# A change to a kernel

A Trainium2 kernel in raw Bass. Each change is traced through the code before it is run; then its result is given, and at the end why.

## The inputs

From the reference program:

~~~python
kernel_name = 'mk_audio_tower_d2_tok_audfeat512_r4_c654dd'
~~~

The reference program's inputs, by name, type and shape:

~~~text
x: float32 [16, 256, 64]
L0_tok_W: float32 [128, 320]
L0_tok_b: float32 [128]
L0_tok_gamma: float32 [128]
L0_tok_beta: float32 [128]
L0_attn_Wq: float32 [128, 128]
L0_attn_Wk: float32 [128, 128]
L0_attn_Wv: float32 [128, 128]
L0_attn_Wo: float32 [128, 128]
L0_attn_lq1: float32 [8]
L0_attn_lk1: float32 [8]
L0_attn_lq2: float32 [8]
L0_attn_lk2: float32 [8]
L0_attn_subln_w: float32 [16]
L0_attn_n1_w: float32 [128]
L0_attn_n1_b: float32 [128]
L0_attn_n2_w: float32 [128]
L0_attn_n2_b: float32 [128]
L0_attn_mln1_w: float32 [128]
L0_attn_mln1_b: float32 [128]
L0_attn_mW1: float32 [512, 128]
L0_attn_mb1: float32 [512]
L0_attn_mln2_w: float32 [512]
L0_attn_mln2_b: float32 [512]
L0_attn_mW2: float32 [128, 512]
L0_attn_mb2: float32 [128]
L0_ffn_ln1_g: float32 [128]
L0_ffn_ln1_b: float32 [128]
L0_ffn_wq: float32 [128, 128]
L0_ffn_wk: float32 [128, 128]
L0_ffn_wv: float32 [128, 128]
L0_ffn_wo: float32 [128, 128]
L0_ffn_ln2_g: float32 [128]
L0_ffn_ln2_b: float32 [128]
L0_ffn_wr: float32 [128, 64]
L0_ffn_w1: float32 [64, 128, 512]
L0_ffn_b1: float32 [64, 512]
L0_ffn_w2: float32 [64, 512, 128]
L0_ffn_b2: float32 [64, 128]
L1_attn_Wl: float32 [16, 128, 128]
L1_attn_bl: float32 [16, 128]
L1_attn_Wq: float32 [16, 128, 32]
L1_attn_Wk: float32 [16, 128, 32]
L1_attn_Wv: float32 [16, 128, 32]
L1_attn_Wo: float32 [128, 512]
L1_attn_bo: float32 [128]
L1_ffn_gate_w: float32 [128, 16]
L1_ffn_gate_b: float32 [16]
L1_ffn_w1: float32 [16, 128, 256]
L1_ffn_b1: float32 [16, 256]
L1_ffn_w2: float32 [16, 256, 128]
L1_ffn_b2: float32 [16, 128]
L1_ffn_gamma: float32 [16, 128]
L1_ffn_beta: float32 [16, 128]
~~~

## The kernel

This version passes the check below. Parts that the changes do not touch are left out, as marked.

~~~python
import numpy as np
import concourse.bass as bass
from concourse import mybir
from contextlib import ExitStack
F32 = mybir.dt.float32
BF16 = mybir.dt.bfloat16
U32 = mybir.dt.uint32
I32 = mybir.dt.int32
ALU = mybir.AluOpType
ACT = mybir.ActivationFunctionType
AX = mybir.AxisListType
P = 128
BATCH, FRAMES, CH = 16, 256, 64
CONTEXT = 5
SEQ = FRAMES - (CONTEXT - 1)
WIN = CONTEXT * CH
D = 128
TOK = SEQ // 2
TILES = 4
PAIR = TILES * TOK
ROUNDS = BATCH // 2
N_TOKENS = BATCH * SEQ
EPS = 1e-5
H0, HD0 = 16, 8
V0, VD0 = 8, 16
LAMBDA_INIT = 0.8 - 0.6 * float(np.exp(-0.3 * 0))
MLP = 512
H1, HD1 = 8, 16
E0, F0 = 64, 512
TOP = 2
CAP = 2 * (N_TOKENS * TOP // E0)
H2, HD2 = 16, 32
E1, F1 = 16, 256
EXPERTS_A_ROUND = 2
C_ROUNDS = E0 // EXPERTS_A_ROUND
DROPPED = 1 << 15
MASKED = -1e30
NC_F = MLP // P
ZERO_ROWS = 16
assert CAP == SEQ and LAMBDA_INIT > 0
PHASE_ROUNDS = {"S": 1, "A": ROUNDS, "B": ROUNDS, "C": C_ROUNDS, "D": ROUNDS}
class Signal:
    def __init__(self, sem, growth):
        self.sem, self.growth, self.start = sem, growth, {}
        total = 0
        for phase, rounds in PHASE_ROUNDS.items():
            self.start[phase] = total
            total += rounds * growth.get(phase, 0)
    def value(self, phase, i, n):
        base = self.start[phase] + n
        return i * self.growth.get(phase, 0) + base
def build(nc, T, out):
    with ExitStack() as ctx:
        build_in(nc, T, out, ctx)
def build_in(nc, T, out, ctx):
    def sb(name, shape, dt=F32):
        return ctx.enter_context(nc.sbuf_tensor(name, shape, dt))
    def part(of, at, shape):
        size = int(np.prod(shape[1:]))
        ap = of[0:shape[0], at:at + size]
        if len(shape) == 2:
            return ap
        names = "abc"[:len(shape) - 1]
        return ap.rearrange(f"p ({' '.join(names)}) -> p {' '.join(names)}", **dict(zip(names, shape[1:])))
    def parts(of, at, *shapes):
        found = []
        for shape in shapes:
            found.append(part(of, at, shape))
            at += int(np.prod(shape[1:]))
        assert at <= of.shape[1], at
        return found
    def signal(name, **growth):
        return Signal(ctx.enter_context(nc.semaphore(name)), growth)
    slot_x = nc.dram_tensor("slot_x", [E0 * CAP, D], F32, kind="Internal").ap()
    slot_y = nc.dram_tensor("slot_y", [E0 * CAP, D], F32, kind="Internal").ap()
    psS = [ctx.enter_context(nc.psum_tensor(f"psS{j}", [P, 512], F32)) for j in range(4)]
    psT = [ctx.enter_context(nc.psum_tensor(f"psT{j}", [P, 512], F32)) for j in range(2)]
    psO = ctx.enter_context(nc.psum_tensor("psO", [P, 512], F32))
    psG = ctx.enter_context(nc.psum_tensor("psG", [P, 512], F32))
    psPV = [psO, psG]
    LATE = 7232
    arena = sb("arena", [P, LATE + 2 * E1 * D])
    y_all = sb("y_all", [P, E1 * F1])
    ident = sb("ident", [P, P])
    before = sb("before", [P, P])
    ones = sb("ones", [P, P])
# ... lines 87 to 127 left out
    b1t = sb("b1t", [P, NC_F, E0])
# ... lines 129 to 146 left out
    bn_m = sb("bn_m", [P, 1])
    bn_c = sb("bn_c", [P, 1])
    hx_all = sb("hx_all", [TOK, ROUNDS * TILES * D])
    gates_all = sb("gates_all", [TOK, ROUNDS * TILES * TOP])
    slots_all = sb("slots_all", [TOK, ROUNDS * TILES * TOP], U32)
    hT = sb("hT", [P, PAIR])
    h = sb("h", [TOK, TILES, D])
    u = sb("u", [TOK, TILES, D])
    n_ = sb("n_", [TOK, TILES, D])
    m_ = sb("m_", [TOK, TILES, D])
    h1 = sb("h1", [TOK, TILES, D])
    xT = sb("xT", [P, PAIR])
    qT = sb("qT", [P, 4, PAIR])
    kT = sb("kT", [P, 4, PAIR])
    big, sq = qT, kT
    v17 = sb("v17", [TOK, TILES, 8, 17])
    head_rows = sb("head_rows", [P, 4])
    k_head = [sb(f"k_head{j}", [P, SEQ]) for j in range(4)]
    nmax = sb("nmax", [TOK, 4, 2])
# ... lines 166 to 191 left out
    pos_e = sb("pos_e", [TOK, TILES, E0])
    carry = sb("carry", [TOK, E0])
    pos_h = sb("pos_h", [TOK, TILES, TOP, E0])
    pos = sb("pos", [TOK, TILES * TOP])
    keep = sb("keep", [TOK, TILES * TOP])
    slot_f = sb("slot_f", [TOK, TILES * TOP])
    drop_f = sb("drop_f", [TOK, TILES * TOP])
    slot_s = sb("slot_s", [TOK, TILES * TOP])
    slot_l = sb("slot_l", [TOK, TILES * TOP])
    slot_u = sb("slot_u", [TOK, TILES * TOP], U32)
    x2 = sb("x2", [TOK, TILES, D])
    in_flight = [parts(arena, s * LATE // 2, [P, F0], [P, NC_F, D], [1, D], [TOK, 2, D], [P, CAP], [P, NC_F, CAP], [TOK, 2, D])
                 for s in range(2)]
    we1, we2, be2, xe, xeT, he, ye = zip(*in_flight)
    v33, gy, hm0, hm1, nrm0, nrm1, nrg, acc = parts(
        arena, 0, [TOK, TILES, H2, HD2 + 1], [TOK, TILES * TOP, D], [P, 2, PAIR], [P, 2, PAIR], [TOK, TILES, D],
        [TOK, TILES, D], [TOK, TILES, D], [TOK, TILES, D])
    hm, nrm = (hm0, hm1), (nrm0, nrm1)
    slot_c = sb("slot_c", [TOK, TILES * TOP], U32)
    gate_c = sb("gate_c", [TOK, TILES * TOP])
    hot1 = sb("hot1", [TOK, TILES, TOP, E1])
    comb2 = sb("comb2", [TOK, TILES, TOP, E1])
    comb = sb("comb", [TOK, TILES, E1])
# ... lines 215 to 221 left out
    LN_B, LN_D = 7, 2
    FM_B, FM_D = 6, 2
    HEADS_B, HEADS_D = 2 * (H0 + H1), 2 * H2
    loaded = signal("loaded", S=0)
    loaded_e = signal("loaded_e", S=0)
# ... lines 227 to 282 left out
    x2_ready = signal("x2_ready", B=1)
    route_psum = signal("route_psum", B=1)
    top_diff = signal("top_diff", B=1, D=1)
    top_exp = signal("top_exp", B=1, D=1)
    hot_ready = signal("hot_ready", B=1)
    rank_psum = signal("rank_psum", B=1)
    slots_ready = signal("slots_ready", B=1)
    scattered = signal("scattered", B=16 * TILES * TOP)
    N = EXPERTS_A_ROUND
    ew_in = [signal(f"ew_in{s}", C=16 * 4) for s in range(2)]
    xe_psum = signal("xe_psum", C=N)
    xe_T = signal("xe_T", C=N)
    eu_psum = signal("eu_psum", C=2 * N)
    eu_act = signal("eu_act", C=2 * N)
    ed_psum = [signal(f"ed_psum{s}", C=1) for s in range(2)]
    ye_ready = signal("ye_ready", C=N)
    ye_out = [signal(f"ye_out{s}", C=16) for s in range(2)]
    idx_ready = signal("idx_ready", D=1)
    gathered = signal("gathered", D=16 * TILES * TOP)
    cat_psum = signal("cat_psum", D=4)
    cat_T = signal("cat_T", D=4)
    gate_psum = signal("gate_psum", D=1)
    comb_ready = signal("comb_ready", D=1)
    combT_psum = signal("combT_psum", D=1)
    combT_ready = signal("combT_ready", D=1)
    beta_psum = signal("beta_psum", D=1)
# ... lines 309 to 322 left out
    def hold(eng, sig, phase, i, n):
        eng.wait_ge(sig.sem, sig.value(phase, i, n))
    def hold_apart(eng, sig, phase, i, n):
        name = str(eng.engine)
        if name not in due:
            due[name] = eng.alloc_register(f"due_{len(due)}")
        eng.reg_mov(due[name], sig.value(phase, i, n))
        eng.wait_ge(ready.sem, 1)
        eng.wait_ge(sig.sem, due[name])
    def bc(ap, axis, shape):
        return ap.unsqueeze(axis).broadcast_to(shape)
    tile = lambda t: slice(t * TOK, (t + 1) * TOK)
    def column(name):
        return T[name].rearrange("(p o) -> p o", o=1)
# ... lines 337 to 356 left out
    expert_loads = [
        (w1e[:, :, :], T["L1_ffn_w1"].rearrange("e d f -> d e f")),
        (w2e[:, :, :, :].rearrange("p e c d -> p (e c) d"), T["L1_ffn_w2"].rearrange("e (c p) d -> p (e c) d", p=P)),
        (gamma_b[:, :, :].rearrange("p e d -> p (e d)"), T["L1_ffn_gamma"].rearrange("e d -> (e d)").partition_broadcast(TOK)),
        (beta_e[:, :], T["L1_ffn_beta"]),
        (b2_row1[:, :, :].rearrange("o e d -> o (e d)"), T["L1_ffn_b2"].rearrange("(o e) d -> o (e d)", o=1)),
    ]
    def heads(ap, n, hd):
        return ap.rearrange("p (n d) -> p n d", d=hd)
# ... lines 366 to 378 left out
    RING = 4
    N_TURNS = len(turns)
# ... lines 381 to 383 left out
    def take_turned(eng, copy, phase, i, off, m, causal_):
        hold(eng, turned, phase, i, off + m + 1)
        if m >= 2:
            hold(eng, mixed, phase, i, off + m - 1)
        if causal_:
            copy(eng, probT[m % 2][:, 0:SEQ], psT[m % 2][0:TOK, 0:SEQ])
            copy(eng, probT[m % 2][:, SEQ + TOK:2 * SEQ], psT[m % 2][0:TOK, SEQ + TOK:2 * SEQ]).then_inc(taken[m % 2].sem, 1)
        else:
            copy(eng, probT[m % 2][:, :], psT[m % 2][0:TOK, 0:2 * SEQ]).then_inc(taken[m % 2].sem, 1)
    def gates(dve, v, phase, i, link):
        hold(dve, top_exp, phase, i, 1)
        link(phase, i, v.tensor_scalar(den[:, :], ex[:, :], 1.0, None, ALU.add))
        link(phase, i, v.reciprocal(gate[:, :, 0], den[:, :]))
        link(phase, i, v.tensor_tensor(gate[:, :, 1], ex[:, :], gate[:, :, 0], ALU.mult))
    CONSTS = 3 + 3 + 6 + 1 + 4 + 1
    CLEARS = E0 * CAP // (126 * ZERO_ROWS)
    block = ctx.enter_context(nc.Block())
    @block.sync
    def _(sp):
        for dst, src in loads:
            sp.dma_start(dst, src, allow_slow_non_contiguous=True).then_inc(loaded.sem, 16)
        sp.wait_ge(const_made.sem, CONSTS)
        rows = slot_x.rearrange("(n p r) d -> n p (r d)", p=126, r=ZERO_ROWS)
        for n in range(rows.shape[0]):
            sp.dma_start(rows[n], zero_t[:, :]).then_inc(cleared.sem, 16)
        with sp.Fori(0, ROUNDS) as i:
            hold_apart(sp, win_psum, "A", i, 0)
            for b in range(2):
                for half in range(2):
                    src = bass.AP(T["x"].tensor, (i * 2 + b) * (FRAMES * CH) + half * TOK * CH,
                                  [[CH, TOK], [1, WIN]])
                    sp.dma_start(xw[:, 2 * b + half, :], src).then_inc(win_in.sem, 16)
        sp.wait_ge(scattered.sem, scattered.value("C", 0, 0))
        sp.wait_ge(round_done.sem, round_done.value("C", 0, 0))
        for dst, src in expert_loads:
            sp.dma_start(dst, src, allow_slow_non_contiguous=True).then_inc(loaded_e.sem, 16)
        with sp.Fori(0, C_ROUNDS) as i:
            for s in range(2):
                e = i * 2 + s
                hold_apart(sp, ed_psum[s], "C", i, 0)
                sp.dma_start(xe[s][:, :, :], bass.AP(slot_x.tensor, e * (CAP * D), [[D, TOK], [TOK * D, 2], [1, D]])).then_inc(ew_in[s].sem, 16)
                sp.dma_start(we1[s][:, :], bass.AP(T["L0_ffn_w1"].tensor, e * (D * F0), [[F0, P], [1, F0]])).then_inc(ew_in[s].sem, 16)
                sp.dma_start(we2[s][:, :, :], bass.AP(T["L0_ffn_w2"].tensor, e * (D * F0), [[D, P], [P * D, NC_F], [1, D]])).then_inc(ew_in[s].sem, 16)
                sp.dma_start(be2[s][:, :], bass.AP(T["L0_ffn_b2"].tensor, e * D, [[D, 1], [1, D]])).then_inc(ew_in[s].sem, 16)
        with sp.Fori(0, ROUNDS) as i:
            hold_apart(sp, me_acc, "D", i, E1)
            sp.dma_start(bass.AP(out.tensor, i * (PAIR * D), [[D, TOK], [TOK * D, TILES], [1, D]]),
                         acc[:, :, :]).then_inc(stored.sem, 16)
        sp.wait_ge(stored.sem, 16 * ROUNDS)
    @block.gpsimd
    def _(pool):
        g = nc.gpsimd
        g.memset(ident[:, :], 0.0).then_inc(const_made.sem, 1)
        g.memset(before[:, :], 1.0).then_inc(const_made.sem, 1)
        g.memset(causal[:, :], 0.0).then_inc(const_made.sem, 1)
        pool.wait_ge(const_made.sem, 3)
        g.affine_select(out=ident[:, :], in_=ident[:, :], compare_op=ALU.not_equal, fill=1.0, base=0,
                        pattern=[[-1, P]], channel_multiplier=1).then_inc(const_made.sem, 1)
        g.affine_select(out=before[:, :], in_=before[:, :], compare_op=ALU.is_gt, fill=0.0, base=0,
                        pattern=[[1, P]], channel_multiplier=-1).then_inc(const_made.sem, 1)
        g.affine_select(out=causal[:, :], in_=causal[:, :], compare_op=ALU.is_ge, fill=MASKED, base=0,
                        pattern=[[-1, TOK]], channel_multiplier=1).then_inc(const_made.sem, 1)
        g.memset(ones[:, :], 1.0).then_inc(const_made.sem, 1)
        g.memset(frac[:, :], 1.0 / MLP).then_inc(const_made.sem, 1)
        g.memset(eps_t[:, :], EPS).then_inc(const_made.sem, 1)
        g.memset(mhalf[:, :], -0.5).then_inc(const_made.sem, 1)
        g.memset(zero_t[:, :], 0.0).then_inc(const_made.sem, 1)
        g.memset(carry[:, :], 0.0).then_inc(const_made.sem, 1)
        g.iota(iota_i[:, :], pattern=[[1, E0]], base=0, channel_multiplier=0).then_inc(const_made.sem, 1)
        for w in (wq0, wk0, wq1, wk1):
            g.memset(w[:, :, :], 0.0).then_inc(const_made.sem, 1)
        g.memset(v17[:, :, :, VD0:VD0 + 1], 1.0).then_inc(const_made.sem, 1)
        pool.wait_ge(bn_link.sem, 1)
        g.tensor_tensor(bn_e[:, :], bn_mv[:, 1:2], eps_t[:, 0:1], ALU.add).then_inc(bn_pool.sem, 1)
        pool.wait_ge(bn_pool.sem, 1)
        g.tensor_tensor(bn_r[:, :], bn_e[:, :], mhalf[:, 0:1], ALU.pow).then_inc(bn_pool.sem, 1)
        def rstd(phase, i, k, n, src, e_sig, mid, r_sig, dst, given):
            hold_apart(pool, given, phase, i, k + 1)
            g.tensor_tensor(mid, src, eps_t[0:TOK, 0:n], ALU.add).then_inc(e_sig.sem, 1)
            hold_apart(pool, e_sig, phase, i, k + 1)
            g.tensor_tensor(dst, mid, mhalf[0:TOK, 0:n], ALU.pow).then_inc(r_sig.sem, 1)
        def norm(phase, i, k):
            rstd(phase, i, k, TILES, ln_mv[:, :, 1], ln_eps, ln_e[:, :], ln_rstd, ln_r[:, :], ln_aggr)
        with pool.Fori(0, ROUNDS) as i:
# ... lines 468 to 473 left out
            for k in range(4, LN_B):
                norm("B", i, k)
            pool.wait_ge(cleared.sem, 16 * CLEARS)
            hold_apart(pool, slots_ready, "B", i, 1)
            for t in range(TILES):
                for k in range(TOP):
                    c = t * TOP + k
                    g.indirect_dma_start(out=slot_x, out_offset=bass.IndirectOffsetOnAxis(ap=slot_u[:, c:c + 1], axis=0),
                                         in_=x2[:, t, :], in_offset=None, bounds_check=E0 * CAP - 1,
                                         oob_is_err=False).then_inc(scattered.sem, 16)
        with pool.Fori(0, C_ROUNDS) as i:
            for s in range(2):
                hold_apart(pool, ye_ready, "C", i, s + 1)
                g.dma_start(bass.AP(slot_y.tensor, (i * 2 + s) * (CAP * D), [[D, TOK], [TOK * D, 2], [1, D]]),
                            ye[s][:, :, :]).then_inc(ye_out[s].sem, 16)
        for s in range(2):
            pool.wait_ge(ye_out[s].sem, 16 * C_ROUNDS)
        with pool.Fori(0, ROUNDS) as i:
            hold_apart(pool, idx_ready, "D", i, 1)
            for c in range(TILES * TOP):
                g.indirect_dma_start(out=gy[:, c, :], out_offset=None, in_=slot_y,
                                     in_offset=bass.IndirectOffsetOnAxis(ap=slot_c[:, c:c + 1], axis=0),
                                     bounds_check=E0 * CAP - 1, oob_is_err=False).then_inc(gathered.sem, 16)
            norm("D", i, 0)
            norm("D", i, 1)
            def scale(e):
                s = e % 2
                rstd("D", i, e, TILES, e_mv[s][:, :, 1], me_e, e_e[:, :], me_r, e_r[:, :], me_var)
                hold_apart(pool, me_r, "D", i, e + 1)
                g.tensor_tensor(e_s[s][:, :], e_r[:, :], comb[:, :, e], ALU.mult).then_inc(me_scale.sem, 1)
# ... lines 504 to 514 left out
    def _(act):
        a = nc.scalar
        act.wait_ge(prep_done.sem, STEP_VBB)
        a.activation(lam_e[:, :], lam_s[:, :], ACT.Exp).then_inc(prep_act.sem, 1)
        act.wait_ge(ready.sem, 1)
        with act.Fori(0, ROUNDS) as i:
            hold_apart(act, conv_psum, "A", i, 1)
            a.activation(y_all[:, bass.ds(i * PAIR, PAIR)], psG[:, 0:PAIR], ACT.Relu,
                         bias=colv["L0_tok_b"][:, :]).then_inc(y_ready.sem, 1)
        def feature_major(phase, i, k, weight, bias):
            hold(act, fm_psum, phase, i, k + 1)
            more = {}
            if weight is not None:
                more["scale"] = weight[:, :]
            if bias is not None:
                more["bias"] = bias[:, :]
            a.activation(xT[:, :], psG[:, 0:PAIR], ACT.Identity, **more).then_inc(fm_ready.sem, 1)
        def queries(phase, i, k, groups, scale, bias):
            for g in range(groups):
                hold(act, q_psum, phase, i, k + g + 1)
                more = {"bias": bias[:, g:g + 1]} if bias is not None else {}
                a.activation(qT[:, g, :], psS[g][:, 0:PAIR], ACT.Identity, scale=scale, **more).then_inc(q_ready.sem, 1)
        def attention(phase, i, off, steps, causal_):
            for m in range(steps + 1):
# ... lines 539 to 547 left out
                if m >= 1 and (m - 1) % 2 == 1:
                    take(act, phase, i, off, m - 1, causal_)
        def take_copy(eng, dst, src):
            return nc.scalar.copy(dst, src) if eng is act else nc.vector.tensor_copy(dst, src)
        def take(eng, phase, i, off, m, causal_):
            take_turned(eng, take_copy, phase, i, off, m, causal_)
        act.wait_ge(bn_ready.sem, 1)
        with act.Fori(0, ROUNDS) as i:
            hold_apart(act, round_done, "B", i, 0)
            a.activation(hT[:, :], y_all[:, bass.ds(i * PAIR, PAIR)], ACT.Identity,
                         bias=bn_c[:, :], scale=bn_s[:, :]).then_inc(hT_ready.sem, 1)
            feature_major("B", i, 0, colv["L0_attn_n1_w"], colv["L0_attn_n1_b"])
            queries("B", i, 0, 4, HD0 ** -0.5, None)
# ... lines 561 to 563 left out
            for c in range(NC_F):
                hold(act, up_psum, "B", i, c + 1)
                a.activation(big[:, c, :], psS[c][:, 0:PAIR], ACT.Gelu,
                             bias=colc["L0_attn_mb1"][:, c:c + 1]).then_inc(up_act.sem, 1)
            feature_major("B", i, 3, colv["L0_ffn_ln1_g"], colv["L0_ffn_ln1_b"])
            queries("B", i, 4, 2, HD1 ** -0.5, None)
            attention("B", i, 2 * H0, 2 * H1, False)
            feature_major("B", i, 4, None, None)
            feature_major("B", i, 5, None, None)
            hold(act, top_diff, "B", i, 1)
            a.activation(ex[:, :], dlt[:, :], ACT.Exp).then_inc(top_exp.sem, 1)
        with act.Fori(0, C_ROUNDS) as i:
            for s in range(2):
                for half in range(2):
                    if half == 0:
                        hold(act, ed_psum[s], "C", i, 0)
                    hold_apart(act, eu_psum, "C", i, 2 * s + half + 1)
                    for q in range(2):
                        c = 2 * half + q
                        last = a.activation(he[s][:, c, :], psS[2 * s + half][:, q * 256:q * 256 + CAP], ACT.Gelu_apprx_tanh,
                                            bias=b1t[:, c, bass.ds(i * 2 + s, 1)])
                    last.then_inc(eu_act.sem, 1)
        with act.Fori(0, ROUNDS) as i:
            feature_major("D", i, 0, None, None)
            queries("D", i, 0, 4, 1.0, qb2)
            attention("D", i, 0, 2 * H2, True)
            for c in range(4):
                hold(act, cat_psum, "D", i, c + 1)
                a.copy(big[:, c, :], psS[c][:, 0:PAIR]).then_inc(cat_T.sem, 1)
            feature_major("D", i, 1, None, None)
            hold(act, top_diff, "D", i, 1)
            a.activation(ex[:, :], dlt[:, :], ACT.Exp).then_inc(top_exp.sem, 1)
            for e in range(E1):
                s = e % 2
                for c in range(2):
# ... lines 599 to 601 left out
                    a.activation(hm[s][:, c, :], psS[2 * s + c][:, 0:PAIR], ACT.Gelu,
                                 bias=b1e[:, c, e:e + 1]).then_inc(mu_act.sem, 1)
    @block.vector
    def _(dve):
        v = nc.vector
        count = [0]
        def step(ins):
            count[0] += 1
            ins.then_inc(dve_link.sem, 1)
            dve.wait_ge(dve_link.sem, count[0])
        dve.wait_ge(const_made.sem, CONSTS)
        dve.wait_ge(loaded.sem, 16 * len(loads))
        v.tensor_copy(iota_f[:, :], iota_i[:, :])
        v.tensor_reduce(head_rows[:, :], ident[:, :].rearrange("p (j r) -> p j r", j=4), AX.X, ALU.add)
# ... lines 616 to 619 left out
        for w, src in ((wq1, nat_fq), (wk1, nat_fk)):
# ... lines 621 to 624 left out
        for k, (src, dst, hd) in enumerate(turns):
            dve.wait_ge(prep_psum.sem, k + 1)
            rows, cols = src.shape[1], src.shape[0]
            ps = psS[k % RING][0:rows, 0:cols]
            v.tensor_copy(dst, ps if hd is None else heads(ps, cols // hd, hd)).then_inc(prep_done.sem, 1)
        dve.wait_ge(prep_done.sem, N_TURNS)
        for c in range(NC_F):
# ... lines 632 to 634 left out
        dve.wait_ge(prep_pool.sem, 1)
        v.tensor_tensor(w2m[:, :, 0:D], w2w[:, :, :], bc(psS[0][:, 0:D], 1, [P, NC_F, D]), ALU.subtract).then_inc(prep_done.sem, 1)
        dve.wait_ge(prep_psum.sem, STEP_B2)
        v.tensor_tensor(b2m_row[:, :], psS[1][0:1, 0:D], mb2_row[:, :], ALU.add).then_inc(prep_done.sem, 1)
# ... lines 639 to 645 left out
        for k, dst in ((STEP_QB, qb2), (STEP_KB, kb2)):
            dve.wait_ge(prep_psum.sem, k + 0)
            v.tensor_copy(dst[:, :], psT[0 if dst is qb2 else 1][:, 0:4]).then_inc(prep_done.sem, 1)
        dve.wait_ge(prep_psum.sem, STEP_VB)
        v.tensor_copy(vb_row[:, :], psO[0:1, :]).then_inc(prep_done.sem, 1)
        dve.wait_ge(prep_psum.sem, STEP_VBB)
        v.tensor_copy(vb2[:, :], psG[0:TOK, :]).then_inc(prep_done.sem, 1)
        dve.wait_ge(prep_act.sem, 1)
        step(v.tensor_tensor(lam_s[:, 0:1], lam_e[:, 1:2], lam_e[:, 0:1], ALU.subtract))
        v.tensor_scalar(neg_lam[:, :], lam_s[:, 0:1], -LAMBDA_INIT, None, ALU.add).then_inc(ready.sem, 1)
        with dve.Fori(0, ROUNDS) as i:
# ... lines 657 to 662 left out
            hold_apart(dve, y_ready, "A", i, 1)
            v.bn_stats(y_stats[:, bass.ds(i * 6, 6)], y_all[:, bass.ds(i * PAIR, PAIR)]).then_inc(y_counted.sem, 1)
        dve.wait_ge(y_counted.sem, ROUNDS)
        v.bn_aggr(bn_mv[:, :], y_stats[:, :]).then_inc(bn_link.sem, 1)
# ... lines 667 to 673 left out
        def link(phase, i, ins):
            done[0] += 1
            ins.then_inc(chain.sem, 1)
            hold_apart(dve, chain, phase, i, done[0])
        def chain_ends(phase):
            assert done[0] == chain.growth[phase], (phase, done[0])
            done[0] = 0
        def norm(phase, i, k, src, dst):
            for t in range(TILES):
                last = v.bn_stats(ln_st[:, t, :], src[t])
# ... lines 684 to 693 left out
        def tiles(x):
            return [x[:, t, :] for t in range(TILES)]
        def keys(phase, i, k, groups, bias):
            for g in range(groups):
                hold(dve, k_psum, phase, i, k + g + 1)
                src = psS[g][:, 0:PAIR]
                ins = v.tensor_copy(kT[:, g, :], src) if bias is None else v.tensor_scalar(kT[:, g, :], src, bias[:, g:g + 1], None, ALU.add)
                ins.then_inc(k_ready.sem, 1)
        def attention(phase, i, off, H, vd, o, causal_, k_ready_n):
            steps = 2 * H
            group0 = off // 4
            def mask(m):
                b, n = m // H, m % H
                if m >= 4:
                    hold(dve, scored, phase, i, off + m - 3)
                v.tensor_scalar(k_head[m % 4][:, :], kT[:, n // 4, b * SEQ:(b + 1) * SEQ], head_rows[:, n % 4:n % 4 + 1], None,
                                ALU.mult).then_inc(k_masked.sem, 1)
            def maximum(m):
                hold(dve, scored, phase, i, off + m + 1)
                s = psS[m % 4]
                if causal_:
                    v.tensor_reduce(nmax[:, m % 4, 0:1], s[0:TOK, 0:TOK], AX.X, ALU.max, negate=True)
                    v.tensor_reduce(nmax[:, m % 4, 1:2], s[0:TOK, 256:256 + SEQ], AX.X, ALU.max, negate=True).then_inc(maxed.sem, 1)
                else:
                    v.tensor_reduce(nmax[:, m % 4, :], s[0:TOK, :].rearrange("p (t k) -> p t k", t=2)[:, :, 0:SEQ],
                                    AX.X, ALU.max, negate=True).then_inc(maxed.sem, 1)
            def divide(m):
                gr = m // 4
                hold(dve, mixed, phase, i, off + m + 1)
                ps = psPV[gr % 2][0:TOK, 0:8 * (vd + 1)].rearrange("p (n t d) -> p n t d", n=4, t=2)
                rd = rden[:, gr % 2, :].rearrange("p (n t) -> p n t", n=4)
                v.reciprocal(rd, ps[:, :, :, vd]).then_inc(recip.sem, 1)
                hold(dve, recip, phase, i, group0 + gr + 1)
                b, n0 = m // H, m % H - 3
                dst = o[:, 2 * b:2 * b + 2, n0 * vd:(n0 + 4) * vd].rearrange("p t (n d) -> p n t d", n=4)
                v.tensor_tensor(dst, ps[:, :, :, 0:vd], bc(rd, 3, [TOK, 4, 2, vd]), ALU.mult).then_inc(normed.sem, 1)
            hold(dve, k_ready, phase, i, k_ready_n)
            for m in range(4):
# ... lines 732 to 744 left out
        with dve.Fori(0, ROUNDS) as i:
# ... lines 746 to 751 left out
            hold(dve, v_psum, "B", i, 1)
            v.tensor_copy(v17[:, :, :, 0:VD0], psG[0:TOK, :].rearrange("p (t n d) -> p t n d", t=TILES, d=VD0)).then_inc(v_ready.sem, 1)
            o0 = o_all[:, :, 0:H0 * VD0]
            attention("B", i, 0, H0, VD0, o_all, False, 4)
# ... lines 756 to 792 left out
            hold(dve, v_psum, "B", i, 2)
            v.tensor_copy(v17[:, :, :, 0:HD1], psG[0:TOK, :].rearrange("p (t n d) -> p t n d", t=TILES, d=HD1)).then_inc(v_ready.sem, 1)
            attention("B", i, 2 * H0, H1, HD1, n_, False, 6)
            hold(dve, proj_psum, "B", i, 2)
# ... lines 797 to 826 left out
            v.tensor_scalar(keep[:, :], pos[:, :], float(CAP), None, ALU.is_lt)
            link("B", i, v.scalar_tensor_tensor(slot_f[:, :], ix8, float(CAP), pos[:, :], ALU.mult, ALU.add))
            link("B", i, v.tensor_scalar(drop_f[:, :], keep[:, :], -float(DROPPED), float(DROPPED), ALU.mult, ALU.add))
            link("B", i, v.tensor_tensor(slot_s[:, :], slot_f[:, :], drop_f[:, :], ALU.add))
            v.tensor_copy(slot_u[:, :], slot_s[:, :]).then_inc(slots_ready.sem, 1)
            link("B", i, v.tensor_tensor(slot_l[:, :], slot_f[:, :], slot_l[:, :], ALU.min))
            v.tensor_copy(slots_all[:, bass.ds(i * (TILES * TOP), TILES * TOP)], slot_l[:, :])
            v.tensor_tensor(gates_all[:, bass.ds(i * (TILES * TOP), TILES * TOP)], gate[:, :, :].rearrange("p t k -> p (t k)"),
                            keep[:, :], ALU.mult).then_inc(round_done.sem, 1)
            chain_ends("B")
        with dve.Fori(0, C_ROUNDS) as i:
            for s in range(2):
                hold(dve, xe_psum, "C", i, s + 1)
                v.tensor_copy(xeT[s][:, :], psG[:, s * 256:s * 256 + CAP]).then_inc(xe_T.sem, 1)
            for s in range(2):
                hold(dve, ed_psum[s], "C", i, 1)
                hold(dve, ye_out[s], "C", i, 0)
                v.tensor_copy(ye[s][:, :, :], psT[s][0:TOK, 0:2 * D].rearrange("p (t d) -> p t d", t=2)).then_inc(ye_ready.sem, 1)
        v.memset(v33[:, :, :, HD2:HD2 + 1], 1.0)
        with dve.Fori(0, ROUNDS) as i:
            hold_apart(dve, round_done, "D", i, 0)
            v.tensor_copy(slot_c[:, :], slots_all[:, bass.ds(i * (TILES * TOP), TILES * TOP)]).then_inc(idx_ready.sem, 1)
            v.tensor_copy(gate_c[:, :], gates_all[:, bass.ds(i * (TILES * TOP), TILES * TOP)])
            link("D", i, v.tensor_copy(h[:, :, :].rearrange("p t d -> p (t d)"), hx_all[:, bass.ds(i * (TILES * D), TILES * D)]))
            hold(dve, gathered, "D", i, 16 * TILES * TOP)
            for k in range(TOP):
                for t in range(TILES):
# ... lines 854 to 856 left out
            norm("D", i, 0, tiles(h), u)
# ... lines 858 to 864 left out
            link("D", i, v.tensor_tensor(h[:, :, :], h[:, :, :], psG[0:TOK, :].rearrange("p (t d) -> p t d", t=TILES), ALU.add))
            link("D", i, v.tensor_tensor(h[:, :, :], h[:, :, :], bc(rowb["L1_attn_bo"][:, :], 1, [TOK, TILES, D]), ALU.add))
            norm("D", i, 1, tiles(h), u)
            hold(dve, gate_psum, "D", i, 1)
            link("D", i, v.tensor_tensor(s16[:, :, :], psT[0][0:TOK, 0:TILES * E1].rearrange("p (t e) -> p t e", t=TILES),
                                         bc(rowb["L1_ffn_gate_b"][:, :], 1, [TOK, TILES, E1]), ALU.add))
# ... lines 871 to 877 left out
            link("D", i, v.tensor_copy(ixf[:, :, :], ix[:, :, 0:TOP]))
            pairs = [TOK, TILES * TOP, E1]
            link("D", i, v.tensor_tensor(hot1[:, :, :, :].rearrange("p t k e -> p (t k) e"), bc(iota_f[0:TOK, 0:E1], 1, pairs),
                                         bc(ixf[:, :, :].rearrange("p t k -> p (t k)"), 2, pairs), ALU.is_equal))
            gates(dve, v, "D", i, link)
            link("D", i, v.tensor_tensor(comb2[:, :, :, :].rearrange("p t k e -> p (t k) e"), hot1[:, :, :, :].rearrange("p t k e -> p (t k) e"),
                                         bc(gate[:, :, :].rearrange("p t k -> p (t k)"), 2, pairs), ALU.mult))
            v.tensor_tensor(comb[:, :, :], comb2[:, :, 0, :], comb2[:, :, 1, :], ALU.add).then_inc(comb_ready.sem, 1)
            hold(dve, combT_psum, "D", i, 1)
            v.tensor_copy(combT[:, :], psT[1][0:E1, 0:PAIR]).then_inc(combT_ready.sem, 1)
            hold(dve, beta_psum, "D", i, 1)
            hold(dve, stored, "D", i, 0)
            v.tensor_tensor(acc[:, :, :], h[:, :, :], psG[0:TOK, :].rearrange("p (t d) -> p t d", t=TILES), ALU.add).then_inc(acc_ready.sem, 1)
            def stats(e):
                s = e % 2
                if e >= 2:
                    hold(dve, me_scale, "D", i, e - 1)
                hold(dve, md_psum, "D", i, e + 1)
                for t in range(TILES):
                    last = v.bn_stats(e_st[s][:, t, :], psT[s][0:TOK, t * D:(t + 1) * D])
                last.then_inc(me_stats.sem, 1)
                hold_apart(dve, me_stats, "D", i, e + 1)
                for t in range(TILES):
                    last = v.bn_aggr(e_mv[s][:, t, :], e_st[s][:, t, :])
                last.then_inc(me_var.sem, 1)
# ... lines 903 to 918 left out
    def _(pe):
        mmul = nc.tensor.matmul
        pe.wait_ge(const_made.sem, CONSTS)
        pe.wait_ge(loaded.sem, 16 * len(loads))
        for k, (src, dst, hd) in enumerate(turns):
            rows, cols = src.shape[1], src.shape[0]
            if k >= RING:
                pe.wait_ge(prep_done.sem, k - RING + 1)
            nc.tensor.transpose(psS[k % RING][0:rows, 0:cols], src, ident[0:cols, 0:cols]).then_inc(prep_psum.sem, 1)
        pe.wait_ge(prep_done.sem, N_TURNS)
        pe.wait_ge(prep_pool.sem, 1)
# ... lines 930 to 935 left out
        pe.wait_ge(prep_done.sem, STEP_B2)
        mmul(psS[2][0:TOK, 0:D], ones[0:1, 0:TOK], b2m_row[:, :], start=True, stop=True).then_inc(prep_psum.sem, 1)
        for n in range(H2):
            pe.wait_ge(prep_done.sem, max(STEP_B2B, STEP_QKV + n - RING))
# ... lines 940 to 950 left out
        pe.wait_ge(prep_done.sem, STEP_VB)
        mmul(psG[0:TOK, :], ones[0:1, 0:TOK], vb_row[:, :], start=True, stop=True).then_inc(prep_psum.sem, 1)
        pe.wait_ge(ready.sem, 1)
        with pe.Fori(0, ROUNDS) as i:
# ... lines 955 to 966 left out
            last.then_inc(conv_psum.sem, 1)
        def turn_to_features(phase, i, src):
            for t in range(TILES):
                last = nc.tensor.transpose(psG[:, tile(t)], src[:, t, :], ident[0:TOK, 0:TOK])
            last.then_inc(fm_psum.sem, 1)
        def project(phase, i, k, groups, wq, wk, v_tiles):
            for g in range(groups):
                mmul(psS[g][:, 0:PAIR], wq[g], xT[:, :], start=True, stop=True).then_inc(q_psum.sem, 1)
            v_tiles()
            for g in range(groups):
                hold(pe, q_ready, phase, i, k + g + 1)
                mmul(psS[g][:, 0:PAIR], wk[g], xT[:, :], start=True, stop=True).then_inc(k_psum.sem, 1)
        def attention(phase, i, off, H, hd, vd, v_of, causal_, heads_a_value):
            steps = 2 * H
# ... lines 981 to 994 left out
            def turn(m):
                hold(pe, probs, phase, i, off + m + 1)
                if m >= 2:
                    hold(pe, taken[m % 2], phase, i, (off + m) // 2)
                for c in range(2):
                    for t in range(2):
                        if causal_ and t < c:
                            continue
                        last = nc.tensor.transpose(psT[m % 2][0:TOK, c * SEQ + t * TOK:c * SEQ + (t + 1) * TOK],
                                                   prob[m % 2][:, t, c * TOK:(c + 1) * TOK], ident[0:TOK, 0:TOK])
                last.then_inc(turned.sem, 1)
            def mix(m):
                b, n = m // H, m % H
                hold(pe, taken[m % 2], phase, i, (off + m) // 2 + 1)
                if m % 4 == 0 and m >= 8:
                    hold(pe, normed, phase, i, (off + m) // 4 - 1)
                for t in range(2):
                    last_c = 0 if causal_ and t == 0 else 1
                    at = ((n % 4) * 2 + t) * (vd + 1)
                    for c in range(last_c + 1):
                        last = mmul(psPV[(m // 4) % 2][0:TOK, at:at + vd + 1], probT[m % 2][:, c * SEQ + t * TOK:c * SEQ + (t + 1) * TOK],
                                    v_of(2 * b + c, n // heads_a_value), start=c == 0, stop=c == last_c)
                last.then_inc(mixed.sem, 1)
# ... lines 1018 to 1026 left out
        def v_small(phase, i, k, w):
            for t in range(TILES):
                last = mmul(psG[0:TOK, t * D:(t + 1) * D], xT[:, tile(t)], w[:, :], start=True, stop=True)
            last.then_inc(v_psum.sem, 1)
        def out_projection(w):
            for t in range(TILES):
                last = mmul(psS[0][0:TOK, t * D:(t + 1) * D], xT[:, tile(t)], w[:, :], start=True, stop=True)
            last.then_inc(proj_psum.sem, 1)
        with pe.Fori(0, ROUNDS) as i:
# ... lines 1036 to 1054 left out
            for c in range(NC_F):
                mmul(psS[c][:, 0:PAIR], w1m[:, c * P:(c + 1) * P], xT[:, :], start=True, stop=True).then_inc(up_psum.sem, 1)
            hold(pe, up_act, "B", i, NC_F)
            for t in range(TILES):
# ... lines 1059 to 1083 left out
            hold(pe, hot_ready, "B", i, 1)
            for t in range(TILES):
                for t2 in range(t + 1):
                    lhs = before if t2 == t else ones
                    mmul(psT[0][0:TOK, t * E0:(t + 1) * E0], lhs[0:TOK, 0:TOK], hots[:, t2, :], start=t2 == 0, stop=t2 == t)
            for t in range(TILES):
                last = mmul(psT[1][0:TOK, 0:E0], ones[0:TOK, 0:TOK], hots[:, t, :], start=t == 0, stop=t == TILES - 1)
            last.then_inc(rank_psum.sem, 1)
        pe.wait_ge(round_done.sem, round_done.value("C", 0, 0))
        with pe.Fori(0, C_ROUNDS) as i:
            def rows_to_features(s):
                hold(pe, ew_in[s], "C", i, 16 * 4)
                hold(pe, xe_T, "C", i, s)
                for t in range(2):
                    last = nc.tensor.transpose(psG[:, s * 256 + t * TOK:s * 256 + (t + 1) * TOK], xe[s][:, t, :], ident[0:TOK, 0:TOK])
                last.then_inc(xe_psum.sem, 1)
            def up(s):
                hold(pe, xe_T, "C", i, s + 1)
                hold(pe, eu_act, "C", i, 2 * s)
                for c in range(NC_F):
                    last = mmul(psS[2 * s + c // 2][:, (c % 2) * 256:(c % 2) * 256 + CAP], we1[s][:, c * P:(c + 1) * P], xeT[s][:, :],
                                start=True, stop=True)
                    if c % 2:
                        last.then_inc(eu_psum.sem, 1)
            def down(s):
                hold(pe, eu_act, "C", i, 2 * s + 2)
                hold(pe, ye_ready, "C", i, s)
                for t in range(2):
                    for c in range(NC_F):
                        mmul(psT[s][0:TOK, t * D:(t + 1) * D], he[s][:, c, tile(t)], we2[s][:, c, :], start=c == 0, stop=False)
                    last = mmul(psT[s][0:TOK, t * D:(t + 1) * D], ones[0:1, 0:TOK], be2[s][:, :], start=False, stop=True)
                last.then_inc(ed_psum[s].sem, 1)
            rows_to_features(0)
            rows_to_features(1)
            up(0)
            up(1)
            down(0)
            down(1)
        pe.wait_ge(loaded_e.sem, 16 * len(expert_loads))
        with pe.Fori(0, ROUNDS) as i:
            hold(pe, round_done, "D", i, 0)
            hold(pe, ln_out, "D", i, 1)
            turn_to_features("D", i, u)
            hold(pe, fm_ready, "D", i, 1)
            def v_wide():
                for t, ps in enumerate((psT[0], psT[1], psO, psG)):
                    mmul(ps[0:TOK, :], xT[:, tile(t)], wv2[:, :], start=True, stop=True).then_inc(v_psum.sem, 1)
            project("D", i, 0, 4, [wq2[:, g * P:(g + 1) * P] for g in range(4)], [wk2[:, g * P:(g + 1) * P] for g in range(4)], v_wide)
            hold(pe, k_ready, "D", i, 4)
# ... lines 1133 to 1140 left out
            for t in range(TILES):
                for c in range(4):
                    last = mmul(psG[0:TOK, t * D:(t + 1) * D], big[:, c, tile(t)], wo2[:, c, :], start=c == 0, stop=c == 3)
            last.then_inc(proj_psum.sem, 1)
            hold(pe, ln_out, "D", i, 2)
            turn_to_features("D", i, u)
            hold(pe, fm_ready, "D", i, 2)
            for t in range(TILES):
                last = mmul(psT[0][0:TOK, t * E1:(t + 1) * E1], xT[:, tile(t)], gate_w[:, :], start=True, stop=True)
            last.then_inc(gate_psum.sem, 1)
            hold(pe, comb_ready, "D", i, 1)
            for t in range(TILES):
                last = nc.tensor.transpose(psT[1][0:E1, tile(t)], comb[:, t, :], ident[0:TOK, 0:TOK])
            last.then_inc(combT_psum.sem, 1)
            hold(pe, combT_ready, "D", i, 1)
            for t in range(TILES):
                last = mmul(psG[0:TOK, t * D:(t + 1) * D], combT[:, tile(t)], beta_e[:, :], start=True, stop=True)
            last.then_inc(beta_psum.sem, 1)
            def up(e):
                s = e % 2
                for c in range(2):
                    if e >= 2:
                        hold(pe, mu_act, "D", i, 2 * (e - 2) + c + 1)
                    mmul(psS[2 * s + c][:, 0:PAIR], w1e[:, e, c * P:(c + 1) * P], xT[:, :], start=True, stop=True).then_inc(mu_psum.sem, 1)
            def down(e):
                s = e % 2
                hold(pe, mu_act, "D", i, 2 * e + 2)
                if e >= 2:
                    hold(pe, me_norm, "D", i, e - 1)
                for t in range(TILES):
                    for c in range(2):
                        mmul(psT[s][0:TOK, t * D:(t + 1) * D], hm[s][:, c, tile(t)], w2e[:, e, c, :], start=c == 0, stop=False)
                    last = mmul(psT[s][0:TOK, t * D:(t + 1) * D], ones[0:1, 0:TOK], b2_row1[:, e, :], start=False, stop=True)
                last.then_inc(md_psum.sem, 1)
# ... lines 1175 to 1179 left out
_OUT = (BATCH, SEQ, D)
def kernel(**inputs):
# ... lines 1182 to 1187 left out
    for name, value in inputs.items():
        a = _np.ascontiguousarray(value)
        arrays["in_" + name] = a
        handles[name] = nc.dram_tensor("in_" + name, a.shape, _mybir.dt.from_np(a.dtype), kind="ExternalInput").ap()
    result = nc.dram_tensor("result", _OUT, _mybir.dt.float32, kind="ExternalOutput").ap()
# ... lines 1193 to 1196 left out
~~~

## The check

Each version is built for the chip and then run in the instruction-level simulator with its race detector on. The run must end, and the outputs must be finite and agree with the reference within bounds. A version can fail by a data race, a semaphore race, a deadlock, NaN or inf, wrong values, a read of memory that it has not written, or a refusal by the build. The simulator fills memory that was never written with NaN and refuses most reads of bytes that still belong to an earlier tile.

## Change 1, to the kernel above

~~~diff
--- before.py
+++ after.py
@@ -31,7 +31,7 @@
 CAP = 2 * (N_TOKENS * TOP // E0)
 H2, HD2 = 16, 32
 E1, F1 = 16, 256
-EXPERTS_A_ROUND = 2
+EXPERTS_A_ROUND = 4
 C_ROUNDS = E0 // EXPERTS_A_ROUND
 DROPPED = 1 << 15
 MASKED = -1e30
@@ -153,7 +153,6 @@
     h = sb("h", [TOK, TILES, D])
     u = sb("u", [TOK, TILES, D])
     n_ = sb("n_", [TOK, TILES, D])
-    m_ = sb("m_", [TOK, TILES, D])
     h1 = sb("h1", [TOK, TILES, D])
     xT = sb("xT", [P, PAIR])
     qT = sb("qT", [P, 4, PAIR])
@@ -200,9 +199,13 @@
     slot_l = sb("slot_l", [TOK, TILES * TOP])
     slot_u = sb("slot_u", [TOK, TILES * TOP], U32)
     x2 = sb("x2", [TOK, TILES, D])
-    in_flight = [parts(arena, s * LATE // 2, [P, F0], [P, NC_F, D], [1, D], [TOK, 2, D], [P, CAP], [P, NC_F, CAP], [TOK, 2, D])
-                 for s in range(2)]
-    we1, we2, be2, xe, xeT, he, ye = zip(*in_flight)
+    SETS = EXPERTS_A_ROUND
+    SET = 2 * F0 + D + 2 * D
+    loads_in_flight = [parts(arena, s * SET, [P, F0], [P, NC_F, D], [1, D], [TOK, 2, D]) for s in range(SETS)]
+    we1, we2, be2, xe = zip(*loads_in_flight)
+    xeT0, xeT1, ye0, ye1 = parts(arena, SETS * SET, [P, CAP], [P, CAP], [TOK, 2, D], [TOK, 2, D])
+    xeT, ye = (xeT0, xeT1), (ye0, ye1)
+    he = [x[:, :, 0:CAP] for x in (qT, kT)]
     v33, gy, hm0, hm1, nrm0, nrm1, nrg, acc = parts(
         arena, 0, [TOK, TILES, H2, HD2 + 1], [TOK, TILES * TOP, D], [P, 2, PAIR], [P, 2, PAIR], [TOK, TILES, D],
         [TOK, TILES, D], [TOK, TILES, D], [TOK, TILES, D])
@@ -289,14 +292,14 @@
     slots_ready = signal("slots_ready", B=1)
     scattered = signal("scattered", B=16 * TILES * TOP)
     N = EXPERTS_A_ROUND
-    ew_in = [signal(f"ew_in{s}", C=16 * 4) for s in range(2)]
-    xe_psum = signal("xe_psum", C=N)
-    xe_T = signal("xe_T", C=N)
-    eu_psum = signal("eu_psum", C=2 * N)
-    eu_act = signal("eu_act", C=2 * N)
-    ed_psum = [signal(f"ed_psum{s}", C=1) for s in range(2)]
-    ye_ready = signal("ye_ready", C=N)
-    ye_out = [signal(f"ye_out{s}", C=16) for s in range(2)]
+    ew_in = [signal(f"ew_in{s}", C=16 * 4) for s in range(N)]
+    xe_psum = [signal(f"xe_psum{s}", C=N // 2) for s in range(2)]
+    xe_T = [signal(f"xe_T{s}", C=N // 2) for s in range(2)]
+    eu_psum = [signal(f"eu_psum{s}", C=N) for s in range(2)]
+    eu_act = [signal(f"eu_act{s}", C=N) for s in range(2)]
+    ed_psum = [signal(f"ed_psum{s}", C=1) for s in range(N)]
+    ye_ready = [signal(f"ye_ready{s}", C=N // 2) for s in range(2)]
+    ye_out = [signal(f"ye_out{s}", C=16 * N // 2) for s in range(2)]
     idx_ready = signal("idx_ready", D=1)
     gathered = signal("gathered", D=16 * TILES * TOP)
     cat_psum = signal("cat_psum", D=4)
@@ -415,16 +418,16 @@
                     sp.dma_start(xw[:, 2 * b + half, :], src).then_inc(win_in.sem, 16)
         sp.wait_ge(scattered.sem, scattered.value("C", 0, 0))
         sp.wait_ge(round_done.sem, round_done.value("C", 0, 0))
-        for dst, src in expert_loads:
-            sp.dma_start(dst, src, allow_slow_non_contiguous=True).then_inc(loaded_e.sem, 16)
         with sp.Fori(0, C_ROUNDS) as i:
-            for s in range(2):
-                e = i * 2 + s
+            for s in range(N):
+                e = i * N + s
                 hold_apart(sp, ed_psum[s], "C", i, 0)
                 sp.dma_start(xe[s][:, :, :], bass.AP(slot_x.tensor, e * (CAP * D), [[D, TOK], [TOK * D, 2], [1, D]])).then_inc(ew_in[s].sem, 16)
                 sp.dma_start(we1[s][:, :], bass.AP(T["L0_ffn_w1"].tensor, e * (D * F0), [[F0, P], [1, F0]])).then_inc(ew_in[s].sem, 16)
                 sp.dma_start(we2[s][:, :, :], bass.AP(T["L0_ffn_w2"].tensor, e * (D * F0), [[D, P], [P * D, NC_F], [1, D]])).then_inc(ew_in[s].sem, 16)
                 sp.dma_start(be2[s][:, :], bass.AP(T["L0_ffn_b2"].tensor, e * D, [[D, 1], [1, D]])).then_inc(ew_in[s].sem, 16)
+        for dst, src in expert_loads:
+            sp.dma_start(dst, src, allow_slow_non_contiguous=True).then_inc(loaded_e.sem, 16)
         with sp.Fori(0, ROUNDS) as i:
             hold_apart(sp, me_acc, "D", i, E1)
             sp.dma_start(bass.AP(out.tensor, i * (PAIR * D), [[D, TOK], [TOK * D, TILES], [1, D]]),
@@ -482,12 +485,13 @@
                                          in_=x2[:, t, :], in_offset=None, bounds_check=E0 * CAP - 1,
                                          oob_is_err=False).then_inc(scattered.sem, 16)
         with pool.Fori(0, C_ROUNDS) as i:
-            for s in range(2):
-                hold_apart(pool, ye_ready, "C", i, s + 1)
-                g.dma_start(bass.AP(slot_y.tensor, (i * 2 + s) * (CAP * D), [[D, TOK], [TOK * D, 2], [1, D]]),
-                            ye[s][:, :, :]).then_inc(ye_out[s].sem, 16)
-        for s in range(2):
-            pool.wait_ge(ye_out[s].sem, 16 * C_ROUNDS)
+            for s in range(N):
+                p, q = s % 2, s // 2
+                hold_apart(pool, ye_ready[p], "C", i, q + 1)
+                g.dma_start(bass.AP(slot_y.tensor, (i * N + s) * (CAP * D), [[D, TOK], [TOK * D, 2], [1, D]]),
+                            ye[p][:, :, :]).then_inc(ye_out[p].sem, 16)
+        for p in range(2):
+            pool.wait_ge(ye_out[p].sem, 16 * E0 // 2)
         with pool.Fori(0, ROUNDS) as i:
             hold_apart(pool, idx_ready, "D", i, 1)
             for c in range(TILES * TOP):
@@ -573,16 +577,18 @@
             hold(act, top_diff, "B", i, 1)
             a.activation(ex[:, :], dlt[:, :], ACT.Exp).then_inc(top_exp.sem, 1)
         with act.Fori(0, C_ROUNDS) as i:
-            for s in range(2):
+            for s in range(N):
+                p, q = s % 2, s // 2
+                if q:
+                    hold(act, ed_psum[s - 2], "C", i, 1)
+                else:
+                    hold(act, ed_psum[s + N - 2], "C", i, 0)
                 for half in range(2):
-                    if half == 0:
-                        hold(act, ed_psum[s], "C", i, 0)
-                    hold_apart(act, eu_psum, "C", i, 2 * s + half + 1)
-                    for q in range(2):
-                        c = 2 * half + q
-                        last = a.activation(he[s][:, c, :], psS[2 * s + half][:, q * 256:q * 256 + CAP], ACT.Gelu_apprx_tanh,
-                                            bias=b1t[:, c, bass.ds(i * 2 + s, 1)])
-                    last.then_inc(eu_act.sem, 1)
+                    hold_apart(act, eu_psum[p], "C", i, 2 * q + half + 1)
+                    for c in (2 * half, 2 * half + 1):
+                        last = a.activation(he[p][:, c, :], psS[2 * p + half][:, (c % 2) * 256:(c % 2) * 256 + CAP], ACT.Gelu_apprx_tanh,
+                                            bias=b1t[:, c, bass.ds(i * N + s, 1)])
+                    last.then_inc(eu_act[p].sem, 1)
         with act.Fori(0, ROUNDS) as i:
             feature_major("D", i, 0, None, None)
             queries("D", i, 0, 4, 1.0, qb2)
@@ -834,14 +840,23 @@
             v.tensor_tensor(gates_all[:, bass.ds(i * (TILES * TOP), TILES * TOP)], gate[:, :, :].rearrange("p t k -> p (t k)"),
                             keep[:, :], ALU.mult).then_inc(round_done.sem, 1)
             chain_ends("B")
-        with dve.Fori(0, C_ROUNDS) as i:
-            for s in range(2):
-                hold(dve, xe_psum, "C", i, s + 1)
-                v.tensor_copy(xeT[s][:, :], psG[:, s * 256:s * 256 + CAP]).then_inc(xe_T.sem, 1)
-            for s in range(2):
+        def rows_turned(i, s):
+            p, q = s % 2, s // 2
+            hold(dve, xe_psum[p], "C", i, q + 1)
+            v.tensor_copy(xeT[p][:, :], (psG, psO)[p][:, 0:CAP]).then_inc(xe_T[p].sem, 1)
+        def expert_steps(i, ahead):
+            for s in range(N):
+                if s + 2 < N or ahead:
+                    rows_turned(i, s + 2)
+                p, q = s % 2, s // 2
                 hold(dve, ed_psum[s], "C", i, 1)
-                hold(dve, ye_out[s], "C", i, 0)
-                v.tensor_copy(ye[s][:, :, :], psT[s][0:TOK, 0:2 * D].rearrange("p (t d) -> p t d", t=2)).then_inc(ye_ready.sem, 1)
+                hold(dve, ye_out[p], "C", i, 16 * q)
+                v.tensor_copy(ye[p][:, :, :], psT[p][0:TOK, 0:2 * D].rearrange("p (t d) -> p t d", t=2)).then_inc(ye_ready[p].sem, 1)
+        rows_turned(0, 0)
+        rows_turned(0, 1)
+        with dve.Fori(0, C_ROUNDS - 1) as i:
+            expert_steps(i, True)
+        expert_steps(C_ROUNDS - 1, False)
         v.memset(v33[:, :, :, HD2:HD2 + 1], 1.0)
         with dve.Fori(0, ROUNDS) as i:
             hold_apart(dve, round_done, "D", i, 0)
@@ -1090,36 +1105,47 @@
                 last = mmul(psT[1][0:TOK, 0:E0], ones[0:TOK, 0:TOK], hots[:, t, :], start=t == 0, stop=t == TILES - 1)
             last.then_inc(rank_psum.sem, 1)
         pe.wait_ge(round_done.sem, round_done.value("C", 0, 0))
-        with pe.Fori(0, C_ROUNDS) as i:
-            def rows_to_features(s):
+        def rows_to_features(i, s):
+            p, q = s % 2, s // 2
+            if s < N:
                 hold(pe, ew_in[s], "C", i, 16 * 4)
-                hold(pe, xe_T, "C", i, s)
-                for t in range(2):
-                    last = nc.tensor.transpose(psG[:, s * 256 + t * TOK:s * 256 + (t + 1) * TOK], xe[s][:, t, :], ident[0:TOK, 0:TOK])
-                last.then_inc(xe_psum.sem, 1)
-            def up(s):
-                hold(pe, xe_T, "C", i, s + 1)
-                hold(pe, eu_act, "C", i, 2 * s)
+            else:
+                hold(pe, ew_in[s - N], "C", i, 2 * 16 * 4)
+            hold(pe, xe_T[p], "C", i, q)
+            for t in range(2):
+                last = nc.tensor.transpose((psG, psO)[p][:, tile(t)], xe[s % N][:, t, :], ident[0:TOK, 0:TOK])
+            last.then_inc(xe_psum[p].sem, 1)
+        def expert_up(i, s):
+            p, q = s % 2, s // 2
+            hold(pe, xe_T[p], "C", i, q + 1)
+            for half in range(2):
+                hold(pe, eu_act[p], "C", i, 2 * q)
+                for c in (2 * half, 2 * half + 1):
+                    last = mmul(psS[2 * p + half][:, (c % 2) * 256:(c % 2) * 256 + CAP], we1[s % N][:, c * P:(c + 1) * P], xeT[p][:, :],
+                                start=True, stop=True)
+                last.then_inc(eu_psum[p].sem, 1)
+        def expert_down(i, s):
+            p, q = s % 2, s // 2
+            hold(pe, eu_act[p], "C", i, 2 * q + 2)
+            hold(pe, ye_ready[p], "C", i, q)
+            for t in range(2):
                 for c in range(NC_F):
-                    last = mmul(psS[2 * s + c // 2][:, (c % 2) * 256:(c % 2) * 256 + CAP], we1[s][:, c * P:(c + 1) * P], xeT[s][:, :],
-                                start=True, stop=True)
-                    if c % 2:
-                        last.then_inc(eu_psum.sem, 1)
-            def down(s):
-                hold(pe, eu_act, "C", i, 2 * s + 2)
-                hold(pe, ye_ready, "C", i, s)
-                for t in range(2):
-                    for c in range(NC_F):
-                        mmul(psT[s][0:TOK, t * D:(t + 1) * D], he[s][:, c, tile(t)], we2[s][:, c, :], start=c == 0, stop=False)
-                    last = mmul(psT[s][0:TOK, t * D:(t + 1) * D], ones[0:1, 0:TOK], be2[s][:, :], start=False, stop=True)
-                last.then_inc(ed_psum[s].sem, 1)
-            rows_to_features(0)
-            rows_to_features(1)
-            up(0)
-            up(1)
-            down(0)
-            down(1)
-        pe.wait_ge(loaded_e.sem, 16 * len(expert_loads))
+                    mmul(psT[p][0:TOK, t * D:(t + 1) * D], he[p][:, c, tile(t)], we2[s][:, c, :], start=c == 0, stop=False)
+                last = mmul(psT[p][0:TOK, t * D:(t + 1) * D], ones[0:1, 0:TOK], be2[s][:, :], start=False, stop=True)
+            last.then_inc(ed_psum[s].sem, 1)
+        def expert_round(i, ahead):
+            for s in range(N):
+                if s + 2 < N or ahead:
+                    rows_to_features(i, s + 2)
+                if s + 1 < N or ahead:
+                    expert_up(i, s + 1)
+                expert_down(i, s)
+        rows_to_features(0, 0)
+        rows_to_features(0, 1)
+        expert_up(0, 0)
+        with pe.Fori(0, C_ROUNDS - 1) as i:
+            expert_round(i, True)
+        expert_round(C_ROUNDS - 1, False)
         with pe.Fori(0, ROUNDS) as i:
             hold(pe, round_done, "D", i, 0)
             hold(pe, ln_out, "D", i, 1)
@@ -1149,6 +1175,7 @@
                 last = mmul(psT[0][0:TOK, t * E1:(t + 1) * E1], xT[:, tile(t)], gate_w[:, :], start=True, stop=True)
             last.then_inc(gate_psum.sem, 1)
             hold(pe, comb_ready, "D", i, 1)
+            pe.wait_ge(loaded_e.sem, 16 * len(expert_loads))
             for t in range(TILES):
                 last = nc.tensor.transpose(psT[1][0:E1, tile(t)], comb[:, t, :], ident[0:TOK, 0:TOK])
             last.then_inc(combT_psum.sem, 1)
~~~

### Trace

1. The diff, in order:
 - `EXPERTS_A_ROUND` goes from 2 to 4, so `C_ROUNDS` goes from 32 to 16.
 - `m_` is deleted.
 - The arena gets four load sets (`we1, we2, be2, xe`), two `xeT` and two `ye`; `he` becomes slices of `qT` and `kT`.
 - Signals: `ew_in` and `ed_psum` become one per set; `xe_psum, xe_T, eu_psum, eu_act, ye_ready, ye_out` one per parity.
 - SP: loads run per `s in range(N)`, and `expert_loads` moves behind the C loop.
 - Pool: `ye[p]` is stored, with new final waits.
 - ACT: the Gelu loop covers four experts over `psS[2p+half]`.
 - DVE: a prologue, 15 looped rounds and one unrolled round; reads `psG`/`psO` and `psT[p]`.
 - PE: a software pipeline with a prologue, 15 looped rounds and one unrolled; `loaded_e` is waited later, in D.

2. Layout. `CAP` = 2 * (8064 // 64) = 252 and `SET` = 1024 + 128 + 256 = 1408, which equals 512 + 512 + 128 + 256. Four sets end at 5632, `xeT` at 5884 and 6136, `ye` at 6392 and 6648. That lies below `LATE` = 7232, so the tail of the arena is untouched. Nothing in SBUF grows; `m_` frees 2 KiB. No printed line uses `m_`; the middle of B is left out, so any use there cannot be checked.

3. Does `he` in `qT`/`kT` collide with B? PE enters C only after `pe.wait_ge(round_done.sem, round_done.value("C", 0, 0))`, which DVE raises at the end of each B round. ACT's first write of `he` waits for `eu_psum`, raised by PE after that. `[:, :, 0:CAP]` of `[P, 4, 504]` gives four rows of 252, and `tile(1)` ends at 252. On leaving C, ACT's `queries` wait for `q_psum` and DVE's `keys` for `k_psum`, both raised by PE matmuls behind the last `expert_down`. The Trainium skill's tensor-engine page says that matmuls start and complete in program order. The alias is ordered on both sides.

4. Signal arithmetic. `value` is i * growth + start + n. `ew_in[s]` grows by 64, `xe_T[p]` by 2, `eu_act[p]` by 4, `ed_psum[s]` by 1, `ye_ready[p]` by 2, `ye_out[p]` by 32. Pool's final wait is 16 * 64 // 2 = 512 = 32 * 16. Nine semaphores are added; the printed set is far from 256. Literal waits for 0 in the prologue are met at once.

5. PE order by hand. Prologue: rows 0, rows 1, up 0. Round 0: rows 2, up 1, down 0; rows 3, up 2, down 1; rows 4, up 3, down 2; rows 5, up 4, down 3. Rows 4 and 5 are experts 0 and 1 of the next round, on sets 0 and 1. Last round, without `ahead`: rows 2, up 1, down 0; rows 3, up 2, down 1; up 3, down 2; down 3. Each of the 64 experts gets exactly one of each stage.

6. Are the load sets safe? For s = 4, `hold(pe, ew_in[s - N], "C", i, 2 * 16 * 4)` asks for 64i + 128, the next round's full four DMAs. SP refills set s only after `ed_psum[s]` reaches i, raised by the matmul that ends `expert_down`, behind that expert's transposes and up. Only one round's four DMAs per semaphore are in flight, and PE waits for the full count, as the DMA page requires. Round 1 set 0 needs `down 0` only, which does not depend on rows 4. No cycle there.

7. Could `xeT[p]` be overwritten while an up reads it? DVE writes it for s + 2 after `xe_psum[p]` from rows s + 2. In step 5's order, up s precedes rows s + 2 for every s: up 0 before rows 2, up 1 before rows 3, up 2 before rows 4, up 3 before rows 5. In-order completion on PE closes this. The PSUM side: rows s + 2 wait for `xe_T[p]` at 2i + q; for rows 4 of round 0 that is 2, experts 0 and 2 copied. `psG` and `psO` are separate banks, so parity 0 and parity 1 do not collide either.

8. `psS` and `he`. `expert_up` waits for `eu_act[p]` at 4i + 2q: for expert 2 it is 2, both halves of expert 0. For s = 4 it is 4i + 4, both experts of that parity. ACT waits for `eu_psum[p]` at 4i + 2q + half + 1, matching one increment per half. Before overwriting `he[p]`, expert 2 waits for `ed_psum[0]` at i + 1, and expert 0 for `ed_psum[2]` at i, experts 1 and 3 likewise. The bias column i * N + s reaches 63. ACT is FIFO, and the increment sits on the second activation of each half.

9. `psT` and `ye`. `expert_down` waits for `ye_ready[p]` at 2i + q, the preceding copy of that bank. DVE waits for `ed_psum[s]` at i + 1 and `ye_out[p]` at 32i + 16q, so the previous store of `ye[p]` has fully landed. For i = 15, q = 1 that is 496, which the parity's 31 earlier stores supply. Pool waits for 2i + q + 1 and addresses expert 4i + s.

10. Can the four engines lock? Round 0: PE rows 2 needs DVE's prologue copy; up 1 needs the other; down 0 needs ACT on expert 0, whose `ed_psum[2]` hold is 0. DVE's step 0 takes `rows_turned(2)`, which PE has sent before down 0, then waits for down 0. PE up 2 needs that copy, already ahead in DVE's queue. PE down 2 needs `ye_ready[0]` at 1, from DVE step 0. Step 2's `rows_turned(4)` follows rows 4, which needs the refill released by down 0. Up 4 needs ACT on expert 2, which waits only for down 0. In the last round DVE skips turns for s = 2, 3, exactly as PE skips rows. Every wait points backwards.

11. Entering D. DVE's `v33` memset at 0 to 2112 covers set 0 and part of set 1; it stands behind `ed_psum` waits for all four sets of round 15. `gy` at 2112 to 3136 is gathered after `idx_ready`, raised after those same waits. `nrm1` and `nrg` overlap `ye` at 6136 to 6648, but pool drains `ye_out` to 512 before it gathers, and the expert loop depends on pool's `me_scale`. Pool's gather also stands behind all stores to `slot_y`.

12. Expert loads moved. `w1e`, `w2e`, `beta_e`, `b2_row1` are read by PE in the combT, `up(e)` and `down(e)` parts; the new `loaded_e` wait stands before all of them. `gamma_b`'s reader is not printed; if it follows `md_psum`, that wait orders it. The loads formerly ran beside C and their data had to survive D's attention, so a buffer written in that stretch could not share their bytes. SP still waits for `round_done` before issuing them.

13. Operand rules: transposes take fp32 126-row inputs with `ident[0:TOK, 0:TOK]` and write 126 columns into one bank; pool touches only SBUF and DRAM. Legal.

14. Weighing: no fault was found on the printed lines. The riskiest new access is DVE's early rewrite of `xeT[p]` two experts ahead, closed by `last.then_inc(xe_psum[p].sem, 1)` on a transpose issued behind the up that reads it. Left over are the unprinted uses of `m_` and `gamma_b`. The forecast is that the check passes.

Verdict before the run: it passes the check (chance of passing: 88 in 100).

### Result

The version passed the check.

## Why change 1 passed

A near version failed with a data race:

~~~text
PsumBankConflict: PSUM bank conflict (core 0): PE WRITE(psG) and the earlier DVE READ(psG) both use PSUM bank 7, partitions 0-31, and nothing orders them: the earlier instruction is DVE instruction #2495 and engine PE is only synchronized with DVE instructions through #2494.
Prior Instruction I-3100 : DVE TensorCopy wait:S[xe_psum0]>=1 out=[dt.float32@arena_set+5632:[[11328, 128], [1, 252]]] in=[dt.float32@psG_set:[[512, 128], [1, 252]]]  update:S[xe_T0]++1
[cut]
~~~

From that version to this one:

~~~diff
--- before.py
+++ after.py
@@ -844,5 +844,5 @@
             p, q = s % 2, s // 2
             hold(dve, xe_psum[p], "C", i, q + 1)
-            v.tensor_copy(xeT[p][:, :], psG[:, p * 256:p * 256 + CAP]).then_inc(xe_T[p].sem, 1)
+            v.tensor_copy(xeT[p][:, :], (psG, psO)[p][:, 0:CAP]).then_inc(xe_T[p].sem, 1)
         def expert_steps(i, ahead):
             for s in range(N):
@@ -1114,5 +1114,5 @@
             hold(pe, xe_T[p], "C", i, q)
             for t in range(2):
-                last = nc.tensor.transpose(psG[:, p * 256 + t * TOK:p * 256 + (t + 1) * TOK], xe[s % N][:, t, :], ident[0:TOK, 0:TOK])
+                last = nc.tensor.transpose((psG, psO)[p][:, tile(t)], xe[s % N][:, t, :], ident[0:TOK, 0:TOK])
             last.then_inc(xe_psum[p].sem, 1)
         def expert_up(i, s):
~~~

The easiest place to break was the staging of transposed rows. The change splits `xe_psum` and `xe_T` by parity, so `hold(pe, xe_T[p], "C", i, q)` does not put PE behind DVE's latest copy of the other parity. That is safe only because `(psG, psO)[p][:, tile(t)]` and `(psG, psO)[p][:, 0:CAP]` give each parity its own PSUM tensor, so the same-parity wait covers the only earlier reader.

The near version kept both parities in `psG`, 256 columns apart, which is one bank. Its message names DVE I-3100, waiting on `xe_psum0` at 1, writing arena 5632 and raising `xe_T0`: the prologue copy for expert 0. The conflicting PE write is likely expert 1's transpose, whose `xe_T1` hold asks for 0 and passes at once. PE was synchronised only through DVE #2494, one short of the read.

The old kernel shared `psG` too, but its single `xe_T` with `hold(pe, xe_T, "C", i, s)` made expert 1 await expert 0's copy.

The deciding rule is in the Trainium skill's PSUM page and in the message: order two engines by bank and quadrant; disjoint columns do not help.

On a chip. No chip run of this version is shown, and a pass in the simulator leaves that open.

The trace in hindsight. The forecast was right. Step 7 decided it: the same-parity `xe_T[p]` hold, with `psG` and `psO` as separate banks. Step 14 instead ranked the early rewrite of `xeT[p]` as riskiest, while the near version broke at the bank that step 7 treats briefly.

Step 10 is false in "which waits only for down 0": ACT on expert 2 also waits on `eu_psum[0]`, at 3 and 4 in round 0, raised by up 2. Up 2 precedes up 4 on PE, so the no-deadlock finding stands.

Steps 2 and 12 rested on left-out lines, for `m_` and for `gamma_b` and the loaded buffers' places. The pass settles both for the simulator.

To carry over. When one semaphore is split per buffer parity, check that the parities no longer share a PSUM bank; disjoint columns of one bank still need an order between the PE write and the other parity's DVE read.
